# A change to a kernel

A Trainium2 kernel in raw Bass. Each change is traced through the code before it is run; then its result is given, and at the end why.

## The inputs

From the reference program:

~~~python
kernel_name = 'mk_early_fusion_d4_tok_img256_r4_555438'
~~~

The reference program's inputs, by name, type and shape:

~~~text
x: float32 [4, 1, 128, 512]
txt: float32 [4, 512, 64]
L0_tok_W: float32 [64, 64]
L0_tok_b: float32 [64]
L0_tok_pos_embed: float32 [1, 1024, 64]
L0_attn_Wq: float32 [64, 64]
L0_attn_bq: float32 [64]
L0_attn_Wk: float32 [64, 64]
L0_attn_bk: float32 [64]
L0_attn_Wv: float32 [64, 64]
L0_attn_bv: float32 [64]
L0_ffn_Wr: float32 [64, 8]
L0_ffn_br: float32 [8]
L0_ffn_W1: float32 [8, 64, 128]
L0_ffn_b1: float32 [8, 128]
L0_ffn_W2: float32 [8, 128, 64]
L0_ffn_b2: float32 [8, 64]
L0_ffn_gamma: float32 [64]
L0_ffn_beta: float32 [64]
L1_attn_w_qkv: float32 [192, 64]
L1_attn_b_qkv: float32 [192]
L1_attn_w_proj: float32 [64, 64]
L1_attn_b_proj: float32 [64]
L1_ffn_route_id: int32 [64]
L1_ffn_Wi: float32 [128, 64]
L1_ffn_bi: float32 [128]
L1_ffn_Wr: float32 [2, 16, 128, 128]
L1_ffn_br: float32 [2, 16, 128]
L1_ffn_Ws: float32 [2, 1, 128, 128]
L1_ffn_bs: float32 [2, 1, 128]
L1_ffn_Wo: float32 [64, 128]
L1_ffn_bo: float32 [64]
L2_attn_W: float32 [64, 64]
L2_attn_b: float32 [64]
L2_ffn_router_w: float32 [32, 64]
L2_ffn_router_b: float32 [32]
L2_ffn_W1: float32 [32, 64, 16]
L2_ffn_b1: float32 [32, 16]
L2_ffn_W2: float32 [32, 16, 64]
L2_ffn_b2: float32 [32, 64]
L3_attn_ln_gamma: float32 [64]
L3_attn_ln_beta: float32 [64]
L3_attn_Wq: float32 [64, 64]
L3_attn_bq: float32 [64]
L3_attn_Wk: float32 [64, 64]
L3_attn_bk: float32 [64]
L3_attn_Wv: float32 [64, 64]
L3_attn_bv: float32 [64]
L3_attn_Wpos: float32 [64, 64]
L3_attn_u_bias: float32 [4, 16]
L3_attn_v_bias: float32 [4, 16]
L3_attn_Wout: float32 [64, 64]
L3_attn_bout: float32 [64]
L3_ffn_ln1_w: float32 [64]
L3_ffn_ln2_w: float32 [64]
L3_ffn_wq: float32 [64, 64]
L3_ffn_wk: float32 [32, 64]
L3_ffn_wv: float32 [32, 64]
L3_ffn_wo: float32 [64, 64]
L3_ffn_router_w: float32 [8, 64]
L3_ffn_w1: float32 [8, 170, 64]
L3_ffn_w2: float32 [8, 64, 170]
L3_ffn_w3: float32 [8, 170, 64]
~~~

## The kernel

This version passes the check below. Parts that the changes do not touch are left out, as marked.

~~~python
import concourse.bass as bass
from concourse import mybir
from contextlib import ExitStack
import numpy as np
F32 = mybir.dt.float32
I32 = mybir.dt.int32
F32R = mybir.dt.float32r
BF16 = mybir.dt.bfloat16
ALU = mybir.AluOpType
ACT = mybir.ActivationFunctionType
AX = mybir.AxisListType
B, D, P = 4, 64, 128
NP_, NT = 1024, 512
S = NP_ + NT
T = S // P
TP = NP_ // P
NB = S // 512
E0, F0 = 8, 128
E1, HID1, GRP = 16, 128, 96
NG = S // GRP
GPB = 4
E2, H2 = 32, 16
C2 = E2 * H2 // P
HEADS, DH = 4, 16
E3, HC3 = 8, 85
TOPK = 64
CHUNKS, PER_CHUNK = 16, 16
CAND_OPS = 3 * CHUNKS
BIG = float(2.0 ** 100)
NEG = -4e30
LN_EPS, RMS_EPS = 1e-5, 1e-6
CAP0 = float(-(-(B * S * 5 // 4) // E0))
ENGINES = 4
SIGNALS = {
    "embed": {"pool_step": 1, "rstd_ready": 2, "xt_copied": 3, "emb_psum": 1, "xt_psum": 3, "q_psum": 3, "k_psum": 3,
        "v_psum": 2, "vec_step": 13, "var_ready": 2, "normed": 1},
    "attn0": {"probs_ready": 12, "pt_by_act": 24, "scores_ready": 12, "pt_psum": 36, "ctx_ready": 12,
        "max_ready": 12, "pt_by_vec": 12, "vec_step": 12, "ctx_copied": 12},
    "mean0": {"rstd_ready": 2, "mean_psum": 1, "logit_psum": 1, "vec_step": 12, "var_ready": 2, "normed": 1,
        "mean_ready": 1},
    "route0": {"exp_out": 3, "vec_step": 33, "exp_in": 3},
    "moe0": {"rstd_ready": 4, "xt_copied": 3, "hid_ready": 6, "xt_psum": 3, "hid_psum": 6, "out_psum": 2,
        "vec_step": 43, "var_ready": 4, "normed": 1, "weights_ready": 1},
    "qkv1": {"weights_spread": 4, "rstd_ready": 2, "xt_copied": 3, "high_ready": 12, "xt_psum": 3, "stack_psum": 12,
        "v_psum": 2, "vec_step": 12, "var_ready": 2, "normed": 1, "low_ready": 12},
    "attn1": {"probs_ready": 24, "pt_by_act": 48, "scores_ready": 24, "pt_psum": 72, "ctx_ready": 24,
        "max_ready": 24, "pt_by_vec": 24, "vec_step": 24, "ctx_copied": 24},
    "moe1": {"rstd_ready": 2, "xt_copied": 6, "hid_ready": 3, "expert_ready": 8, "xt_psum": 6, "proj_psum": 2,
        "hid_psum": 3, "expert_psum": 8, "out_psum": 2, "bias_ready": 1, "vec_step": 15, "var_ready": 2, "normed": 1},
    "sim2": {"pool_step": 1, "rstd_ready": 3, "xt_copied": 6, "xt_psum": 6, "v_psum": 2, "vec_step": 16,
        "var_ready": 3, "normed": 2},
    "attn2": {"row_copied": 12, "probs_ready": 12, "pt_by_act": 36, "scores_ready": 12, "unsure_summed": 12,
        "pt_psum": 36, "ctx_ready": 12, "cand_step": 576, "vec_step": 264, "unsure_ready": 12, "sparse_ready": 12,
        "ctx_copied": 12},
    "moe2": {"rstd_ready": 2, "xt_copied": 6, "hid_ready": 12, "xt_psum": 6, "logit_psum": 1, "hid_psum": 12,
        "out_psum": 2, "vec_step": 18, "var_ready": 2, "normed": 2},
    "rel3a": {"pool_step": 7, "upper_cleared": 1, "rstd_ready": 4, "rot_used": 6, "xt_copied": 3, "qv_ready": 6,
        "content_ready": 6, "xt_psum": 3, "v_psum": 2, "q_psum": 6, "k_psum": 6, "rot_psum": 6, "vec_step": 27,
        "bias_ready": 1, "var_ready": 4, "normed": 1, "v_copied": 1, "k_copied": 6, "rot_ready": 6},
    "attn3a": {"queries_alone": 24, "probs_ready": 24, "pt_by_act": 48, "scores_ready": 24, "side_ready": 24,
        "pt_psum": 72, "ctx_ready": 24, "vec_step": 48, "side_read": 24, "max_ready": 24, "pt_by_vec": 24,
        "ctx_copied": 24},
    "rel3b": {"pool_step": 6, "rot_used": 6, "qv_ready": 6, "content_ready": 6, "q_psum": 6, "k_psum": 6,
        "rot_psum": 6, "k_copied": 6, "rot_ready": 6},
    "attn3b": {"queries_alone": 24, "probs_ready": 24, "pt_by_act": 48, "scores_ready": 24, "side_ready": 24,
        "pt_psum": 72, "ctx_ready": 24, "vec_step": 48, "side_read": 24, "max_ready": 24, "pt_by_vec": 24,
        "ctx_copied": 24},
    "rope4": {"rstd_ready": 4, "xt_copied": 6, "xt_psum": 6, "proj_psum": 2, "qkv_psum": 3, "turned_ready": 3,
        "high_ready": 3, "low_ready": 3, "spread_ready": 3, "stack_psum": 18, "stack_by_act": 9, "stack_by_vec": 9, "rows_cleared": 4,
        "vec_step": 24, "var_ready": 4, "normed": 1},
    "attn4": {"part_ready": 64, "part_read": 64, "shift_ready": 3, "shift_psum": 3, "shift_by_act": 6, "shift_by_vec": 6,
# ... lines 72 to 77 left out
def const_layout():
    return [
        ("ident", P, P), ("mask_low", P, P), ("mask_line", P, P + 1),
        ("mean", P, P), ("half", P, 2 * T), ("iota8", P, 8), ("iota32", P, 32),
        ("tok_w", 65, D), ("pos", P, TP * D),
# ... lines 83 to 95 left out
CONST_AT = {}
# ... lines 97 to 100 left out
CONST_COLS = _at
EXPERT_AT = CONST_AT["w1_4"][1]
SETUP_AT = CONST_AT["rope_c"][1]
class Ledger:
    def __init__(self, nc, ctx):
        self.nc, self.seen = nc, {}
        names = ["phase_left", "res_free"] + sorted({n for p in SIGNALS.values() for n in p})
        self.sems = {n: ctx.enter_context(nc.semaphore(n)) for n in names}
        self.pass_ended, self.pass_opened, self.turn = (ctx.enter_context(nc.semaphore(n))
                                                        for n in ("pass_ended", "pass_opened", "turn"))
    def phases(self, phase):
        return [p for p in PLAN if phase in p][0]
    def before(self, phase, name):
        phases = self.phases(phase)
        return sum(SIGNALS[p].get(name, 0) for p in phases[:phases.index(phase)])
    def ended(self, phase):
        return (self.phases(phase).index(phase) + 1) * ENGINES
    def end_pass(self, eng, passes):
        eng.drain().then_inc(self.pass_ended, 1)
        if eng is self.nc.gpsimd:
            eng.wait_ge(self.pass_ended, passes * (ENGINES + 1))
            eng.sem_inc(self.turn, 1)
            nums = sorted(s.num for s in self.sems.values())
            assert nums == list(range(nums[0], nums[0] + len(nums)))
            eng.sem_clear(range(nums[0], nums[0] + len(nums)))
            eng.drain().then_inc(self.pass_opened, 1)
        else:
            eng.wait_ge(self.pass_opened, passes)
            eng.sem_inc(self.turn, 1)
class Phase:
    def __init__(self, ledger, name):
        self.led, self.name, self.mine = ledger, name, {}
    def mark(self, name):
        self.mine[name] = self.mine.get(name, 0) + 1
        seen = self.led.seen.setdefault(self.name, {})
        seen[name] = seen.get(name, 0) + 1
        return self.led.sems[name], 1
    def after(self, name, k):
        return self.led.sems[name], self.led.before(self.name, name) + k
    def own(self, name):
        return self.after(name, self.mine[name])
    def leave(self, eng):
        eng.drain().then_inc(self.led.sems["phase_left"], 1)
        eng.wait_ge(self.led.sems["phase_left"], self.led.ended(self.name))
PLAN = [
    ["embed", "attn0", "mean0"],
# ... lines 147 to 150 left out
def units_of(kind):
    heads = {"attn0": [0], "attn1": [0, 1], "attn2": [0], "attn3a": [0, 1], "attn3b": [2, 3]}[kind]
    return [(h, q) for h in heads for q in range(T)]
def build(nc, consts, patches, txt, route, w_route, pe_low, pe_up, out):
    with ExitStack() as ctx:
        def sb(name, shape, dt=F32):
            return ctx.enter_context(nc.sbuf_tensor(name, shape, dt))
        cst = sb("cst", [P, EXPERT_AT])
        with nc.sbuf_tensor("experts_in", [P, SETUP_AT - EXPERT_AT], F32) as experts_in:
# ... lines 160 to 170 left out
        with nc.sbuf_tensor("qlo", [P, 2, S], F32) as qlo, nc.sbuf_tensor("qup", [P, 2, S], F32) as qup:
# ... lines 172 to 187 left out
        negmax = sb("negmax", [P, 48])
        rowsum = sb("rowsum", [P, 48])
        qz = sb("qz", [P, HEADS, 2, P])
        rinv = sb("rinv", [P, 48])
        lg0 = sb("lg0", [P, B, E0])
        r0 = sb("r0", [P, 8, B, E0])
        r0s = sb("r0s", [P, 8, B])
        oh0 = sb("oh0", [P, B, 2 * E0])
        wt0 = sb("wt0", [P, B, 2 * E0])
        ohb = sb("ohb", [P, 2 * E0])
        wtb = sb("wtb", [P, 2 * E0])
        mean_t = sb("mean_t", [P, P])
        w1s = sb("w1s", [P, 2, F0])
        w2s = sb("w2s", [P, 2, D])
        b2s = sb("b2s", [P, 2, D])
        bias1 = sb("bias1", [P, 2, NG])
        bias3 = sb("bias3", [80, HEADS])
        lg = sb("lg", [P, 5, T * E3])
        wt4 = sb("wt4", [P, T, E3])
        route_sb = sb("route_sb", [1, B * NG], I32)
        ps = ctx.enter_context(nc.psum_tensor("ps", [P, 8, 512], F32))
        xp = qup[0:65, 0, 0:NP_]
        txt_in = qup[:, 1, 0:(T - TP) * D].rearrange("p (t d) -> p t d", d=D)
        prob = big[:, 0:2 * S].rearrange("p (s n) -> p s n", s=2)
        pt = big[:, 2 * S:4 * S].rearrange("p (s g n) -> p s g n", s=2, g=NB)
        hid = big[:, :].rearrange("p (c n) -> p c n", c=4)
        xt2 = qup[:, 0, :]
# ... lines 215 to 234 left out
        def K(name):
            rows, at, cols = CONST_AT[name]
            return cst[0:rows, at:at + cols]
        def W(name):
            _, at, cols = CONST_AT[name]
            return cst[:, at:at + cols]
        STACK_BANKS = (0, 1, 2, 3, 7)
        ident = K("ident")
# ... lines 243 to 253 left out
        def dsem(name):
            return ctx.enter_context(nc.semaphore(name))
# ... lines 256 to 262 left out
        CONST_DMAS = 16 * 8
        def chain(ph, eng):
            def link(ins):
                ins.then_inc(*ph.mark("vec_step"))
                eng.wait_ge(*ph.own("vec_step"))
            return link
        def pool_chain(ph, pool):
            def link(ins):
                ins.then_inc(*ph.mark("pool_step"))
                pool.wait_ge(*ph.own("pool_step"))
            return link
        def bc(ap, shape):
            return ap.unsqueeze(2).to_broadcast(shape)
        def per_token(ap):
            return ap.unsqueeze(1).to_broadcast([P, T, D])
        def norm_vec(ph, dve, src, dst, n, centre=True, eps=LN_EPS):
            done = [0, 0]
            tiles_of = [slice(0, T // 2), slice(T // 2, T)]
            def in_turn(step):
                for k, t in enumerate(tiles_of):
                    if done[k]:
                        dve.wait_ge(*ph.after("vec_step", done[k]))
                    step(t).then_inc(*ph.mark("vec_step"))
                    done[k] = ph.mine["vec_step"]
            def each(ap, t):
                return bc(ap[:, t], [P, T // 2, D])
# ... lines 289 to 305 left out
        def norm_pool(ph, pool, n):
            for k, t in enumerate((slice(0, T // 2), slice(T // 2, T))):
                pool.wait_ge(*ph.after("var_ready", 2 * n - 1 + k))
                nc.gpsimd.tensor_tensor(st[:, 4, t], st[:, 3, t], K("half")[:, t], ALU.pow).then_inc(*ph.mark("rstd_ready"))
                pool.wait_ge(*ph.own("rstd_ready"))
        def clear_upper(ph, pool):
            nc.gpsimd.memset(qlo[D:P, :, :], 0.0).then_inc(*ph.mark("pool_step"))
            pool.wait_ge(*ph.own("pool_step"))
        def ready_vec(ph, dve, name="normed"):
            nc.vector.tensor_copy(st[:, 15, 0:1], st[:, 4, 0:1]).then_inc(*ph.mark(name))
        def keep_clock(bank, n):
            for _ in range(n):
                nc.tensor.matmul(ps[:, bank, :], ident, K("pos"), start=True, stop=True)
        def transpose_pe(ph, src, banks, width=D):
            for t in range(T):
                ins = nc.tensor.transpose(ps[0:width, banks[t // 4], (t % 4) * P:(t % 4 + 1) * P], src[:, t, :], ident)
                if t % 4 == 3:
                    ins.then_inc(*ph.mark("xt_psum"))
        def transpose_act(ph, act, dst, banks, n0=0, width=D):
            for j in range(NB):
                act.wait_ge(*ph.after("xt_psum", n0 + j + 1))
                nc.scalar.copy(dst[0:width, 512 * j:512 * (j + 1)], ps[0:width, banks[j], :]).then_inc(*ph.mark("xt_copied"))
        def rows_pe(ph, w, src, banks, name, n=D):
            for t in range(T):
                ins = nc.tensor.matmul(ps[:, banks[t // 6], (t % 6) * n:(t % 6 + 1) * n], src[:, t * P:(t + 1) * P], w,
                                       start=True, stop=True)
                if t % 6 == 5:
                    ins.then_inc(*ph.mark(name))
        def rows_bank(banks, i, n=D):
            return ps[:, banks[i], 0:6 * n].rearrange("p (t d) -> p t d", d=n)
# ... lines 336 to 347 left out
        def qkv_act(ph, act):
            transpose_act(ph, act, xt, [0, 1, 2])
            for j in range(NB):
                act.wait_ge(*ph.after("k_psum", j + 1))
                nc.scalar.copy(kt[0:D, 512 * j:512 * (j + 1)], ps[0:D, (6 + j) % 8, :])
        def qkv_vec(ph, dve, scale):
            for j in range(NB):
                dve.wait_ge(*ph.after("q_psum", j + 1))
                nc.vector.tensor_scalar(qt[0:D, 512 * j:512 * (j + 1)], ps[0:D, 3 + j, :], scale, None, ALU.mult)
            for i in range(2):
                dve.wait_ge(*ph.after("v_psum", i + 1))
                nc.vector.tensor_copy(v[:, 6 * i:6 * i + 6, :], rows_bank([1, 2], i))
        def stack_blocks():
            return [(hd, j, w) for hd in range(2) for j in range(NB) for w in range(2)]
        def stack_pool(ph, pool):
            for w, name in enumerate(("q1", "k1")):
                for hd in range(2):
                    nc.gpsimd.tensor_copy(spread[:, w, hd, :, :],
                                          W(name)[:, 32 * hd:32 * hd + 32].unsqueeze(1).to_broadcast([P, 4, 32]))\
                        .then_inc(*ph.mark("weights_spread"))
                    pool.wait_ge(*ph.own("weights_spread"))
# ... lines 369 to 381 left out
        def stack_act(ph, act):
            transpose_act(ph, act, xt, [0, 1, 2])
            for i, (hd, j, w) in enumerate(stack_blocks()):
                act.wait_ge(*ph.after("stack_psum", i + 1))
                nc.scalar.activation((q_stack, k_stack)[w][:, hd, 512 * j:512 * (j + 1)].bitcast(F32R), ps[:, 3 + i % 5, :],
                                     ACT.Identity, scale=(float(32 ** -0.5), 1.0)[w]).then_inc(*ph.mark("high_ready"))
        def stack_vec(ph, dve):
            for i, (hd, j, w) in enumerate(stack_blocks()):
                dve.wait_ge(*ph.after("high_ready", i + 1))
                for a, b in (((64, 128),), ((32, 64), (96, 128)))[w]:
                    part = (q_stack, k_stack)[w][a:b, hd, 512 * j:512 * (j + 1)]
                    ins = nc.vector.scalar_tensor_tensor(part.bitcast(F32R), ps[a:b, 3 + i % 5, :],
                                                         (float(32 ** -0.5), 1.0)[w], part, ALU.mult, ALU.subtract)
                ins.then_inc(*ph.mark("low_ready"))
            for i in range(2):
                dve.wait_ge(*ph.after("v_psum", i + 1))
                nc.vector.tensor_copy(v[:, 6 * i:6 * i + 6, :], rows_bank([1, 2], i))
        def tiles(kind, q):
            return T
        def groups(kind, q):
            return -(-tiles(kind, q) // 4)
        def before_groups(kind, u):
            return sum(groups(kind, q) for _, q in units_of(kind)[:u])
        def slot_of(kind, u):
            return 0 if kind == "attn2" else u % 2
        def early(kind):
            return kind in ("attn0", "attn1")
        def copier(kind, g):
            return "pt_by_vec" if kind != "attn2" and g == 1 else "pt_by_act"
        def copied(kind, u, g):
            name = copier(kind, g)
            last = sum(copier(kind, i) == name for i in range(g + 1))
            return name, last + sum(copier(kind, i) == name for _, q in units_of(kind)[:u] for i in range(groups(kind, q)))
        def context_of(kind, hd):
            w, at = {"attn0": (D, 0), "attn1": (32, 32 * hd), "attn2": (D, 0)}.get(
                kind, (DH, DH * hd))
            return ps[:, 7, 448 + at:448 + at + w]
        def alone(kind):
            return kind.startswith("attn3")
        def head_rows(kind, hd):
            return (2, slice(64, 80)) if kind.startswith("attn3") else (hd, slice(32 * hd, 32 * hd + 32))
        def attn_pool(ph, pool, kind):
            link = pool_chain(ph, pool)
            for u, (hd, q) in enumerate(units_of(kind)):
                slot, rows = head_rows(kind, hd)
                if u >= 2:
                    pool.wait_ge(*ph.after("side_ready" if kind.startswith("attn3") else "scores_ready", u - 1))
                src = qlo[rows, hd % 2, :] if kind.startswith("attn3") else qt[rows, :]
                nc.gpsimd.tensor_copy(qz[rows, slot, u % 2, :], src[:, q * P:(q + 1) * P]).then_inc(*ph.mark("queries_alone"))
                pool.wait_ge(*ph.own("queries_alone"))
        def attn_pe(ph, pe, kind):
            units = units_of(kind)
            def scores(u, j):
                hd, q = units[u]
                if u >= len(units) or 4 * j >= tiles(kind, q):
                    return
                if j == 0 and u >= 2:
                    pe.wait_ge(*ph.after("row_copied" if kind == "attn2" else "probs_ready", u - 1))
                bank = ps[:, 3 * (u % 2) + j, :]
                lo, hi = 4 * j, min(4 * j + 4, tiles(kind, q))
                qs = slice(q * P, (q + 1) * P)
                if kind.startswith("attn3"):
                    s = hd % 2
                    cut = min(max(q, lo), hi)
                    parts = [(lo, cut, qlo, klo), (cut, hi, qup, kup)]
                    parts = [(a, b, qq, kk) for a, b, qq, kk in parts if a < b]
                    for a, b, qq, kk in parts:
                        ins = nc.tensor.matmul(bank[:, (a - lo) * P:(b - lo) * P], qq[:, s, qs], kk[:, s, a * P:b * P],
                                               start=True, stop=True)
                elif kind == "attn1":
                    ins = nc.tensor.matmul(bank, q_stack[:, hd, qs].bitcast(F32R), k_stack[:, hd, lo * P:hi * P].bitcast(F32R),
                                           start=True, stop=True)
                else:
                    qq = qt[:, qs]
                    if alone(kind):
                        pe.wait_ge(*ph.after("queries_alone", u + 1))
                        qq = qz[:, hd, u % 2, :]
                    ins = nc.tensor.matmul(bank[:, 0:(hi - lo) * P], qq, kt[:, lo * P:hi * P], start=True, stop=True)
                if hi == tiles(kind, q):
                    ins.then_inc(*ph.mark("scores_ready"))
            def side(u):
                hd, q = units[u]
                s = hd % 2
                if u >= 2:
                    pe.wait_ge(*ph.after("ctx_copied", u - 1))
                qs = slice(q * P, (q + 1) * P)
                n = min(P + 1, S - q * P)
                nc.tensor.matmul(ps[:, 7, 0:P], qlo[:, s, qs], klo[:, s, qs], start=True, stop=True)
                pe.wait_ge(*ph.after("queries_alone", u + 1))
                nc.tensor.matmul(ps[:, 7, P:P + n], qz[:, 2, u % 2, :], klo[:, s, q * P:q * P + n], start=True, stop=True)\
                    .then_inc(*ph.mark("side_ready"))
            def turn(u, g):
                if g == 0:
                    pe.wait_ge(*ph.after("probs_ready", u + 1))
                if g > 0:
                    pe.wait_ge(*ph.after(*copied(kind, u, g - 1)))
                elif u > 0:
                    pe.wait_ge(*ph.after(*copied(kind, u - 1, groups(kind, units[u - 1][1]) - 1)))
                n = min(4, tiles(kind, units[u][1]) - 4 * g)
                for i in range(n):
                    ins = nc.tensor.transpose(ps[:, 6, i * P:(i + 1) * P], prob[:, slot_of(kind, u), (4 * g + i) * P:(4 * g + i + 1) * P],
                                              ident)
                ins.then_inc(*ph.mark("pt_psum"))
            def context(u, g):
                hd, q = units[u]
                pe.wait_ge(*ph.after(*copied(kind, u, g)))
                if g == 0:
                    if u > 0:
                        pe.wait_ge(*ph.after("ctx_copied", u))
                    if kind.startswith("attn3") and u + 1 < len(units):
                        pe.wait_ge(*ph.after("side_read", u + 2))
                n = tiles(kind, q)
                for i in range(4 * g, min(4 * g + 4, n)):
                    ins = nc.tensor.matmul(ps[:, 7, 448:448 + D], pt[:, slot_of(kind, u), g, (i % 4) * P:(i % 4 + 1) * P],
                                           v[:, i, :], start=(i == 0), stop=(i == n - 1))
                if g == groups(kind, q) - 1:
                    ins.then_inc(*ph.mark("ctx_ready"))
            for u in (0, 1):
                for j in range(NB):
                    scores(u, j)
            if kind.startswith("attn3"):
                side(0)
            for u in range(len(units)):
                more = groups(kind, units[u][1])
                ahead = u + 2 < len(units)
                if kind == "attn2":
                    for j in range(NB if ahead else 0):
                        scores(u + 2, j)
                    ahead = False
                    pe.wait_ge(*ph.after("unsure_ready", u + 1))
                    nc.tensor.matmul(ps[:, 7, 0:1], K("mean"), unsure, start=True, stop=True).then_inc(*ph.mark("unsure_summed"))
                turn(u, 0)
                if ahead:
                    scores(u + 2, 0)
                if kind.startswith("attn3") and u + 1 < len(units):
                    if u == 0:
                        pe.wait_ge(*ph.after("side_read", 1))
                    else:
                        pe.wait_ge(*ph.after("ctx_copied", u))
                    side(u + 1)
                if more > 1:
                    turn(u, 1)
                context(u, 0)
                if ahead:
                    scores(u + 2, 1)
                if more > 2:
                    turn(u, 2)
                if more > 1:
                    context(u, 1)
                if ahead:
                    scores(u + 2, 2)
                if more > 2:
                    context(u, 2)
        def copy_group(ph, eng, kind, u, g, copy):
            q = units_of(kind)[u][1]
            n = min(4, tiles(kind, q) - 4 * g) * P
            eng.wait_ge(*ph.after("pt_psum", before_groups(kind, u) + g + 1))
            if u >= 2 or (u == 1 and kind == "attn2"):
                eng.wait_ge(*ph.after("ctx_ready", u if kind == "attn2" else u - 1))
            copy(pt[:, slot_of(kind, u), g, 0:n], ps[:, 6, 0:n]).then_inc(*ph.mark(copier(kind, g)))
        def attn_act(ph, act, kind):
            units = units_of(kind)
            def exps(u):
                q = units[u][1]
                n = tiles(kind, q) * P
                if kind == "attn2":
                    act.wait_ge(*ph.after("sparse_ready", u + 1))
                    src, bias = sparse, 0.0
                else:
                    act.wait_ge(*ph.after("max_ready", u + 1))
                    src = ps[:, 3 * (u % 2):3 * (u % 2) + NB, :].rearrange("p b n -> p (b n)")[:, 0:n]
                    bias = negmax[:, u:u + 1]
                if kind == "attn2" and u >= 1:
                    act.wait_ge(*ph.after("pt_psum", before_groups(kind, u)))
                elif u >= 2:
                    act.wait_ge(*ph.after("pt_psum", before_groups(kind, u - 1)))
                nc.scalar.activation(prob[:, slot_of(kind, u), 0:n], src, ACT.Exp, bias=bias,
                                     accum_out=rowsum[:, u:u + 1]).then_inc(*ph.mark("probs_ready"))
            def copy_row(u):
                act.wait_ge(*ph.after("scores_ready", u + 1))
                if u >= 2:
                    act.wait_ge(*ph.after("sparse_ready", u - 1))
                nc.scalar.copy(row_copy[u % 2], ps[:, 3 * (u % 2):3 * (u % 2) + NB, :].rearrange("p b n -> p (b n)"))\
                    .then_inc(*ph.mark("row_copied"))
            if kind == "attn2":
                copy_row(0)
                copy_row(1)
            else:
                exps(0)
            for u in range(len(units)):
                if kind == "attn2":
                    if u + 2 < len(units):
                        copy_row(u + 2)
                    exps(u)
                for g in range(groups(kind, units[u][1])):
                    if copier(kind, g) == "pt_by_act":
                        copy_group(ph, act, kind, u, g, nc.scalar.copy)
                    if g == 0 and u + 1 < len(units) and kind != "attn2" and not kind.startswith("attn3"):
                        exps(u + 1)
                if u + 1 < len(units) and kind.startswith("attn3"):
                    exps(u + 1)
        def attn_vec(ph, dve, kind, dest):
# ... lines 584 to 599 left out
            def place_side(u):
                hd, q = units[u]
                flat = ps[:, 3 * (u % 2):3 * (u % 2) + NB, :].rearrange("p b n -> p (b n)")
                dve.wait_ge(*ph.after("scores_ready", u + 1))
                dve.wait_ge(*ph.after("side_ready", u + 1))
                m = min(P + 1, S - q * P)
                link(nc.vector.copy_predicated(flat[:, q * P:(q + 1) * P], K("mask_low").bitcast(I32), ps[:, 7, 0:P]))
                ins = nc.vector.copy_predicated(flat[:, q * P:q * P + m], K("mask_line")[:, 0:m].bitcast(I32),
                                                ps[:, 7, P:P + m])
                ins.then_inc(*ph.mark("side_read"))
                dve.wait_ge(*ph.own("side_read"))
            def maxima(u):
                hd, q = units[u]
                n = tiles(kind, q) * P
                flat = ps[:, 3 * (u % 2):3 * (u % 2) + NB, :].rearrange("p b n -> p (b n)")
                if kind != "attn2":
                    dve.wait_ge(*ph.after("scores_ready", u + 1))
                if kind == "attn2":
                    row, cand_c = row_copy[u % 2], cand[u % 2].rearrange("p (c k) -> p c k", c=CHUNKS)
                    ahead = u + 1 < len(units)
                    def beside(step):
                        if ahead and step == 4:
                            dve.wait_ge(*ph.after("row_copied", u + 2))
                        if ahead and step >= 4:
                            for i in range(4 * (step - 4), 4 * (step - 3)):
                                candidates(u + 1, i)
                    src = cand[u % 2]
                    for r in range(TOPK // 8):
                        nc.vector.max(top8[:, r, :], src).then_inc(*ph.mark("vec_step"))
                        k = ph.mine["vec_step"]
                        beside(2 * r)
                        dve.wait_ge(*ph.after("vec_step", k))
                        nc.vector.match_replace(cand_left, top8[:, r, :], src, -4.0).then_inc(*ph.mark("vec_step"))
                        k = ph.mine["vec_step"]
                        beside(2 * r + 1)
                        dve.wait_ge(*ph.after("vec_step", k))
                        src = cand_left
                    link(nc.vector.max(top8[:, TOPK // 8, :], src))
                    last = top8[:, TOPK // 8 - 1, 7:8]
                    if u >= 1:
                        dve.wait_ge(*ph.after("probs_ready", u))
                    link(nc.vector.tensor_reduce(limit, cand_c[:, :, PER_CHUNK - 1], AX.X, ALU.max))
                    link(nc.vector.tensor_tensor(limit, limit, top8[:, TOPK // 8, 0:1], ALU.max))
                    nc.vector.tensor_tensor(unsure, limit, last, ALU.is_ge).then_inc(*ph.mark("unsure_ready"))
                    link(nc.vector.scalar_tensor_tensor(sparse, row, last, row, ALU.is_ge, ALU.mult))
                    dve.wait_ge(*ph.after("unsure_summed", u + 1))
                    link(nc.vector.tensor_scalar(unsure_any, ps[0:1, 7, 0:1], 0.0, None, ALU.is_gt))
                    any_row = dve.value_load(unsure_any, min_val=0, max_val=1)
                    with dve.If(any_row > 0):
                        src = row
                        for r in range(TOPK // 8):
                            nc.vector.max(top8[:, r, :], src)
                            dve.drain()
                            nc.vector.match_replace(sparse, top8[:, r, :], src, -4.0)
                            dve.drain()
                            src = sparse
                        nc.vector.scalar_tensor_tensor(sparse, sparse, -3.0, row, ALU.is_lt, ALU.mult)
                        dve.drain()
                    nc.vector.tensor_copy(limit, last).then_inc(*ph.mark("sparse_ready"))
                    return
                nc.vector.tensor_reduce(negmax[:, u:u + 1], flat[:, 0:n], AX.X, ALU.max, negate=True)\
                    .then_inc(*ph.mark("max_ready"))
            if kind == "attn2":
                dve.wait_ge(*ph.after("row_copied", 1))
                for i in range(CAND_OPS):
                    candidates(0, i)
                dve.wait_ge(*ph.own("cand_step"))
            if kind.startswith("attn3"):
                place_side(0)
            maxima(0)
            if early(kind):
                maxima(1)
            for u in range(len(units)):
                hd, q = units[u]
                if u + 1 < len(units):
                    if kind.startswith("attn3"):
                        place_side(u + 1)
                    elif not early(kind):
                        maxima(u + 1)
                for g in range(groups(kind, q)):
                    if copier(kind, g) == "pt_by_vec":
                        copy_group(ph, dve, kind, u, g, nc.vector.tensor_copy)
                if u + 1 < len(units) and kind.startswith("attn3"):
                    maxima(u + 1)
                if u + 2 < len(units) and early(kind):
                    maxima(u + 2)
                dve.wait_ge(*ph.after("probs_ready", u + 1))
                link(nc.vector.reciprocal(rinv[:, u:u + 1], rowsum[:, u:u + 1]))
                dve.wait_ge(*ph.after("ctx_ready", u + 1))
                dest(u, hd, q, context_of(kind, hd), rinv[:, u:u + 1]).then_inc(*ph.mark("ctx_copied"))
        def q4(e):
            return (q_stack, q_more)[e // 2][:, e % 2, :]
        def k4(g):
            return k_stack[:, g, :]
        def parts4(jb):
            return [(hd, 4 * jb + i, lo, min(lo + 8, 4 * jb + i + 1))
                    for i in range(4) for hd in range(HEADS) for lo in range(0, 4 * jb + i + 1, 8)]
        def parts_before(jb):
            return sum(len(parts4(i)) for i in range(jb))
        def steps4(jb):
            return 4 * (jb + 1)
        def cross_before(jb):
            return sum(HEADS * steps4(i) for i in range(jb))
        def reach(jb, kt):
            return max(0, kt - 4 * jb) * P
# ... lines 705 to 721 left out
            def shifts(jb):
                pe.wait_ge(*ph.after("shift_ready", jb + 1))
                if jb >= 2:
                    pe.wait_ge(*ph.after("ctx_written", jb - 1))
                for i in range(4):
                    ins = nc.tensor.matmul(ps[:, 4, i * P:(i + 1) * P], shift[:, i, :], ident, start=True, stop=True)
                ins.then_inc(*ph.mark("shift_psum"))
# ... lines 729 to 745 left out
            def weigh(jb, kt):
                n = cross_before(jb) + HEADS * kt
                off = reach(jb, kt)
                if kt == 0 and jb >= 1:
                    pe.wait_ge(*ph.after("sums_copied", jb))
                pe.wait_ge(*ph.after("cross_done", n + HEADS))
                for hd in range(HEADS):
                    ins = nc.tensor.matmul(ps[32 * hd:32 * hd + 32, 7, off:512], v4[:, kt, hd // 2, :],
                                           weight[:, (n + hd) % 8, off:512], start=(kt == 0), stop=(kt == steps4(jb) - 1))
                if kt == steps4(jb) - 1:
                    ins.then_inc(*ph.mark("sums_ready"))
            def turn_back(jb):
                pe.wait_ge(*ph.after("sums_copied", jb + 1))
                if jb >= 1:
                    pe.wait_ge(*ph.after("ctx_written", jb))
                if jb + 1 < NB:
                    pe.wait_ge(*ph.after("shift_by_act", 2 * (jb + 2)))
                    pe.wait_ge(*ph.after("shift_by_vec", 2 * (jb + 2)))
                for i in range(4):
                    ins = nc.tensor.transpose(ps[:, 4, i * P:(i + 1) * P], sums[:, i * P:(i + 1) * P], ident)
                ins.then_inc(*ph.mark("turn_psum"))
# ... lines 767 to 786 left out
            def shift_rows(jb):
                act.wait_ge(*ph.after("shift_psum", jb + 1))
                for hd in (0, 1):
                    nc.scalar.copy(q4(hd)[64:66, 512 * jb:512 * (jb + 1)].bitcast(F32R), ps[32 * hd:32 * hd + 2, 4, :])\
                        .then_inc(*ph.mark("shift_by_act"))
# ... lines 792 to 806 left out
        def causal_vec(ph, dve):
            link = chain(ph, dve)
            def give(jb):
                dve.wait_ge(*ph.after("turn_psum", jb + 1))
                out4 = ps[:, 4, :].rearrange("p (t e d) -> p t e d", t=4, e=HEADS)
                scale = rinv[:, 0:16].rearrange("p (t e) -> p t e", e=HEADS)
                link(nc.vector.reciprocal(scale, out4[:, :, :, DH]))
                nc.vector.tensor_tensor(ctxt[:, 4 * jb:4 * jb + 4, :].rearrange("p t (e d) -> p t e d", e=HEADS),
                                        out4[:, :, :, 0:DH], scale.unsqueeze(3).to_broadcast([P, 4, HEADS, DH]), ALU.mult)\
                    .then_inc(*ph.mark("ctx_written"))
# ... lines 817 to 840 left out
        def add_to_h(u, hd, q, o, r):
            return nc.vector.scalar_tensor_tensor(h[:, q, :], o, r, h[:, q, :], ALU.mult, ALU.add)
        def to_ctxt(w):
            def put(u, hd, q, o, r):
                return nc.vector.tensor_scalar(ctxt[:, q, w * hd:w * hd + w], o, r, None, ALU.mult)
            return put
        def top2_onehots(link, src, oh1, oh2, tmp, m, iota, shape):
            for oh, s in ((oh1, src), (oh2, tmp)):
                link(nc.vector.tensor_reduce(m, s, AX.X, ALU.max))
                link(nc.vector.tensor_tensor(oh, s, bc(m, shape), ALU.is_equal))
                link(nc.vector.tensor_tensor(oh, oh, iota, ALU.mult))
                link(nc.vector.tensor_reduce(m, oh, AX.X, ALU.max))
                link(nc.vector.tensor_tensor(oh, oh, bc(m, shape), ALU.is_equal))
                if oh is oh1 and oh2 is not None:
                    link(nc.vector.scalar_tensor_tensor(tmp, oh, -BIG, src, ALU.mult, ALU.add))
                if oh2 is None:
                    return
# ... lines 858 to 870 left out
            def load_tokens(b):
                sp.dma_start(xp, patches[bass.ds(b, 1), :, :].rearrange("a p n -> (a p) n")).then_inc(patches_in, 16)
                sp.dma_start(txt_in, txt[bass.ds(b, 1), :, :].rearrange("a (t p) d -> (a p) t d", p=P)).then_inc(patches_in, 16)
            def load_experts(b):
                for g in range(NG):
                    e = sp.value_load(route_sb[0:1, bass.ds(b * NG + g, 1)], min_val=0, max_val=E1 - 1)
                    for layer in range(2):
                        sp.dma_start(rw[:, layer, g, :], w_route[layer, bass.ds(e, 1), :, :].rearrange("a p n -> (a p) n"))\
                            .then_inc(weights_in, 16)
# ... lines 880 to 892 left out
            def store_row(b):
                sp.wait_ge(led.sems["phase_left"], led.ended("moe4"))
                sp.dma_start(out[bass.ds(b, 1), :, :].rearrange("a (t p) d -> (a p) t d", p=P), res[:, :, :])\
                    .then_inc(stored, 16)
# ... lines 897 to 988 left out
        def _(act):
# ... lines 990 to 1006 left out
            with act.Fori(0, B) as b:
# ... lines 1008 to 1086 left out
                for i in range(0, 6 * NB, 2):
# ... lines 1088 to 1090 left out
                    nc.scalar.activation(dst[0:64, 512 * j:512 * (j + 1)].bitcast(F32R), ps[0:64, STACK_BANKS[i % 5], :],
                                         ACT.Identity, scale=0.25 if e < HEADS else 1.0).then_inc(*ph.mark("stack_by_act"))
                ph.leave(act)
                ph = Phase(led, "attn4")
# ... lines 1095 to 1350 left out
        @block.vector
        def _(dve):
            dve.wait_ge(consts_in, CONST_DMAS)
            for layer in range(2):
                nc.vector.tensor_tensor(wsi[:, layer, :], wsi[:, layer, :], ident, ALU.add)
            nc.vector.memset(w_qkv4[:, :], 0.0)
            nc.vector.tensor_copy(ident_b[:, :], ident)
            nc.vector.tensor_scalar(future_b[:, :], setup_in[:, 2 * S + 544:2 * S + 544 + P].bitcast(I32), NEG, None, ALU.mult)
            nc.vector.drain()
            at = 2 * S
            for n, (heads, step, to) in enumerate(((HEADS, 1, 0), (2, 2, 64))):
                w = setup_in[0:64, at + 256 * n:at + 256 * n + P].rearrange("p (e z) -> p e z", z=32 * step)
                nc.vector.tensor_copy(w_qkv4[0:64, to:to + DH * heads].rearrange("p (e d) -> p e d", d=DH), w[:, :, 0:DH])
            nc.vector.tensor_copy(w_qkv4[0:64, 96:P], setup_in[0:64, at + 512:at + 544])
            dve.wait_ge(tables_psum, 1)
            for k in range(2):
                nc.vector.tensor_copy(rope_t[:, k, :, :], ps[:, 1 + k, 0:T * DH].rearrange("p (t d) -> p t d", d=DH))
            dve.drain().then_inc(tables_copied, 1)
            rough = big[:, 0:SETUP_AT - EXPERT_AT]
            nc.vector.tensor_copy(rough.bitcast(F32R), experts_in[:, :])
            nc.vector.drain()
            nc.vector.tensor_tensor(experts[D:P, :].bitcast(F32R), experts_in[D:P, :], rough[D:P, :], ALU.subtract)
            nc.vector.tensor_copy(experts[0:D, :].bitcast(F32R), experts_in[0:D, :])
# ... lines 1374 to 1438 left out
            with dve.Fori(0, B) as b:
# ... lines 1440 to 1592 left out
                for i in range(1, 6 * NB, 2):
# ... lines 1594 to 1596 left out
                    nc.vector.tensor_scalar(dst[0:64, 512 * j:512 * (j + 1)].bitcast(F32R), ps[0:64, STACK_BANKS[i % 5], :],
                                            0.25 if e < HEADS else 1.0, None, ALU.mult).then_inc(*ph.mark("stack_by_vec"))
                ph.leave(dve)
                ph = Phase(led, "attn4")
# ... lines 1601 to 1621 left out
                L = [lg[:, i, :].rearrange("p (t e) -> p t e", e=E3) for i in range(5)]
# ... lines 1623 to 1644 left out
                def mix(j):
                    dve.wait_ge(*ph.after("down_psum", E3 * (j + 1)))
                    if j == 0:
                        dve.wait_ge(led.sems["res_free"], 1)
                    for t in range(4):
                        tt = 4 * j + t
                        link(nc.vector.tensor_tensor(moe_w.rearrange("p (e d) -> p e d", e=E3),
                                                     ps[:, 4 + t, :].rearrange("p (e d) -> p e d", e=E3),
                                                     bc(wt4[:, tt, :], [P, E3, D]), ALU.mult))
                        link(nc.vector.tensor_reduce(sq[:, tt, :], moe_w.rearrange("p (e d) -> p d e", e=E3), AX.X, ALU.add))
                        nc.vector.tensor_tensor(res[:, tt, :], sq[:, tt, :], y[:, tt, :], ALU.add).then_inc(*ph.mark("mixed"))
# ... lines 1656 to 1689 left out
    def pe(pos):
        t = np.zeros((D, len(pos)))
        t[0::2], t[1::2] = np.sin(w[:, None] * pos), np.cos(w[:, None] * pos)
        return t
# ... lines 1694 to 1700 left out
    for hd in range(HEADS):
# ... lines 1702 to 1706 left out
    def aug(w, bias):
        return np.concatenate([w.T, bias[None, :]], 0)
    def rep(vec):
        return np.repeat(vec.reshape(1, -1), P, 0)
# ... lines 1711 to 1739 left out
    for hd in range(HEADS):
# ... lines 1741 to 1767 left out
    for name, (rows, at, cols) in CONST_AT.items():
# ... lines 1769 to 1776 left out
def kernel(**inputs):
# ... lines 1778 to 1784 left out
    args = {k[3:]: nc.dram_tensor(k, a.shape, _mybir.dt.from_np(a.dtype), kind="ExternalInput").ap() for k, a in arrays.items()}
    out = nc.dram_tensor("out_dram", (B, S, D), F32, kind="ExternalOutput").ap()
# ... lines 1787 to 1790 left out
~~~

## The check

Each version is built for the chip and then run in the instruction-level simulator with its race detector on. The run must end, and the outputs must be finite and agree with the reference within bounds. A version can fail by a data race, a semaphore race, a deadlock, NaN or inf, wrong values, a read of memory that it has not written, or a refusal by the build. The simulator fills memory that was never written with NaN and refuses most reads of bytes that still belong to an earlier tile. The race detector takes semaphore waits and drains, with what follows from them, as order. Queue order serves between TensorE's matmuls and transposes, except in the row-tile case below; on another engine it does not order a compute instruction's write after an earlier compute instruction's read, whatever the distance. It also counts as data races, when nothing orders them, two engines on one PSUM bank and 32-partition quadrant, reads included; two matmuls from different row tiles of one tiling mode into one bank and quadrant; and two Pool instructions in which different Q7 cores both read or both write the same 16 partitions, the cores being counted from each operand's start partition. A wait on an engine's compute instruction covers its earlier compute instructions. Most reads of SBUF or PSUM bytes last written under another tensor's name are refused, padding included.

## Change 1, to the kernel above

~~~diff
--- before.py
+++ after.py
@@ -34,7 +34,7 @@
 SIGNALS = {
     "embed": {"pool_step": 1, "rstd_ready": 2, "xt_copied": 3, "emb_psum": 1, "xt_psum": 3, "q_psum": 3, "k_psum": 3,
         "v_psum": 2, "vec_step": 13, "var_ready": 2, "normed": 1},
-    "attn0": {"probs_ready": 12, "pt_by_act": 24, "scores_ready": 12, "pt_psum": 36, "ctx_ready": 12,
+    "attn0": {"strips_ready": 12, "strips_copied": 12, "probs_ready": 12, "pt_by_act": 24, "scores_ready": 12, "pt_psum": 36, "ctx_ready": 12,
         "max_ready": 12, "pt_by_vec": 12, "vec_step": 12, "ctx_copied": 12},
     "mean0": {"rstd_ready": 2, "mean_psum": 1, "logit_psum": 1, "vec_step": 12, "var_ready": 2, "normed": 1,
         "mean_ready": 1},
@@ -43,7 +43,7 @@
         "vec_step": 43, "var_ready": 4, "normed": 1, "weights_ready": 1},
     "qkv1": {"weights_spread": 4, "rstd_ready": 2, "xt_copied": 3, "high_ready": 12, "xt_psum": 3, "stack_psum": 12,
         "v_psum": 2, "vec_step": 12, "var_ready": 2, "normed": 1, "low_ready": 12},
-    "attn1": {"probs_ready": 24, "pt_by_act": 48, "scores_ready": 24, "pt_psum": 72, "ctx_ready": 24,
+    "attn1": {"strips_ready": 24, "strips_copied": 24, "probs_ready": 24, "pt_by_act": 48, "scores_ready": 24, "pt_psum": 72, "ctx_ready": 24,
         "max_ready": 24, "pt_by_vec": 24, "vec_step": 24, "ctx_copied": 24},
     "moe1": {"rstd_ready": 2, "xt_copied": 6, "hid_ready": 3, "expert_ready": 8, "xt_psum": 6, "proj_psum": 2,
         "hid_psum": 3, "expert_psum": 8, "out_psum": 2, "bias_ready": 1, "vec_step": 15, "var_ready": 2, "normed": 1},
@@ -57,12 +57,12 @@
     "rel3a": {"pool_step": 7, "upper_cleared": 1, "rstd_ready": 4, "rot_used": 6, "xt_copied": 3, "qv_ready": 6,
         "content_ready": 6, "xt_psum": 3, "v_psum": 2, "q_psum": 6, "k_psum": 6, "rot_psum": 6, "vec_step": 27,
         "bias_ready": 1, "var_ready": 4, "normed": 1, "v_copied": 1, "k_copied": 6, "rot_ready": 6},
-    "attn3a": {"queries_alone": 24, "probs_ready": 24, "pt_by_act": 48, "scores_ready": 24, "side_ready": 24,
+    "attn3a": {"strips_ready": 24, "strips_copied": 24, "queries_alone": 24, "probs_ready": 24, "pt_by_act": 48, "scores_ready": 24, "side_ready": 24,
         "pt_psum": 72, "ctx_ready": 24, "vec_step": 48, "side_read": 24, "max_ready": 24, "pt_by_vec": 24,
         "ctx_copied": 24},
     "rel3b": {"pool_step": 6, "rot_used": 6, "qv_ready": 6, "content_ready": 6, "q_psum": 6, "k_psum": 6,
         "rot_psum": 6, "k_copied": 6, "rot_ready": 6},
-    "attn3b": {"queries_alone": 24, "probs_ready": 24, "pt_by_act": 48, "scores_ready": 24, "side_ready": 24,
+    "attn3b": {"strips_ready": 24, "strips_copied": 24, "queries_alone": 24, "probs_ready": 24, "pt_by_act": 48, "scores_ready": 24, "side_ready": 24,
         "pt_psum": 72, "ctx_ready": 24, "vec_step": 48, "side_read": 24, "max_ready": 24, "pt_by_vec": 24,
         "ctx_copied": 24},
     "rope4": {"rstd_ready": 4, "xt_copied": 6, "xt_psum": 6, "proj_psum": 2, "qkv_psum": 3, "turned_ready": 3,
@@ -197,6 +197,8 @@
         ohb = sb("ohb", [P, 2 * E0])
         wtb = sb("wtb", [P, 2 * E0])
         mean_t = sb("mean_t", [P, P])
+        strips = sb("strips", [P, 2, P])
+        fold = {32: sb("fold32", [P, 32]), 64: sb("fold64", [P, 64])}
         w1s = sb("w1s", [P, 2, F0])
         w2s = sb("w2s", [P, 2, D])
         b2s = sb("b2s", [P, 2, D])
@@ -415,7 +417,9 @@
         def context_of(kind, hd):
             w, at = {"attn0": (D, 0), "attn1": (32, 32 * hd), "attn2": (D, 0)}.get(
                 kind, (DH, DH * hd))
-            return ps[:, 7, 448 + at:448 + at + w]
+            return ps[:, 7, 448 + (at if kind == "attn2" else 0):448 + (at if kind == "attn2" else 0) + w]
+        def strip_width(kind):
+            return D if kind == "attn0" else 32
         def alone(kind):
             return kind.startswith("attn3")
         def head_rows(kind, hd):
@@ -462,8 +466,6 @@
             def side(u):
                 hd, q = units[u]
                 s = hd % 2
-                if u >= 2:
-                    pe.wait_ge(*ph.after("ctx_copied", u - 1))
                 qs = slice(q * P, (q + 1) * P)
                 n = min(P + 1, S - q * P)
                 nc.tensor.matmul(ps[:, 7, 0:P], qlo[:, s, qs], klo[:, s, qs], start=True, stop=True)
@@ -482,27 +484,45 @@
                     ins = nc.tensor.transpose(ps[:, 6, i * P:(i + 1) * P], prob[:, slot_of(kind, u), (4 * g + i) * P:(4 * g + i + 1) * P],
                                               ident)
                 ins.then_inc(*ph.mark("pt_psum"))
-            def context(u, g):
+            def context_2(u, g):
+                pe.wait_ge(*ph.after(*copied(kind, u, g)))
+                if g == 0 and u > 0:
+                    pe.wait_ge(*ph.after("ctx_copied", u))
+                for i in range(4 * g, 4 * g + 4):
+                    ins = nc.tensor.matmul(ps[:, 7, 448:448 + D], pt[:, slot_of(kind, u), g, (i % 4) * P:(i % 4 + 1) * P],
+                                           v[:, i, :], start=(i == 0), stop=(i == T - 1))
+                if g == NB - 1:
+                    ins.then_inc(*ph.mark("ctx_ready"))
+            def context(u):
                 hd, q = units[u]
-                pe.wait_ge(*ph.after(*copied(kind, u, g)))
-                if g == 0:
-                    if u > 0:
-                        pe.wait_ge(*ph.after("ctx_copied", u))
-                    if kind.startswith("attn3") and u + 1 < len(units):
-                        pe.wait_ge(*ph.after("side_read", u + 2))
-                n = tiles(kind, q)
-                for i in range(4 * g, min(4 * g + 4, n)):
-                    ins = nc.tensor.matmul(ps[:, 7, 448:448 + D], pt[:, slot_of(kind, u), g, (i % 4) * P:(i % 4 + 1) * P],
-                                           v[:, i, :], start=(i == 0), stop=(i == n - 1))
-                if g == groups(kind, q) - 1:
-                    ins.then_inc(*ph.mark("ctx_ready"))
+                w = strip_width(kind)
+                n = P // w
+                for g in range(NB):
+                    pe.wait_ge(*ph.after(*copied(kind, u, g)))
+                if u > 0:
+                    pe.wait_ge(*ph.after("ctx_copied", u))
+                if kind.startswith("attn3"):
+                    pe.wait_ge(*ph.after("side_read", min(u + 3, len(units))))
+                at = {"attn0": 0, "attn1": 32 * hd}.get(kind, 32 * (hd // 2))
+                for i in range(T):
+                    s = i % n
+                    ins = nc.tensor.matmul(ps[w * s:w * s + w, 7, 264:264 + P], v[:, i, at:at + w],
+                                           pt[:, u % 2, i // 4, (i % 4) * P:(i % 4 + 1) * P],
+                                           start=(i < n), stop=(i >= T - n), skip_group_check=True)
+                ins.then_inc(*ph.mark("strips_ready"))
+            def join(u):
+                hd, q = units[u]
+                w = strip_width(kind)
+                pe.wait_ge(*ph.after("strips_copied", u + 1))
+                side = fold[w][:, DH * (hd % 2):DH * (hd % 2) + DH] if kind.startswith("attn3") else fold[w][:, :]
+                nc.tensor.matmul(context_of(kind, hd), strips[:, u % 2, :], side, start=True, stop=True)\
+                    .then_inc(*ph.mark("ctx_ready"))
             for u in (0, 1):
                 for j in range(NB):
                     scores(u, j)
             if kind.startswith("attn3"):
                 side(0)
             for u in range(len(units)):
-                more = groups(kind, units[u][1])
                 ahead = u + 2 < len(units)
                 if kind == "attn2":
                     for j in range(NB if ahead else 0):
@@ -514,30 +534,35 @@
                 if ahead:
                     scores(u + 2, 0)
                 if kind.startswith("attn3") and u + 1 < len(units):
-                    if u == 0:
-                        pe.wait_ge(*ph.after("side_read", 1))
-                    else:
-                        pe.wait_ge(*ph.after("ctx_copied", u))
+                    pe.wait_ge(*ph.after("side_read", u + 1))
+                    if u >= 2:
+                        pe.wait_ge(*ph.after("ctx_copied", u - 1))
                     side(u + 1)
-                if more > 1:
-                    turn(u, 1)
-                context(u, 0)
+                turn(u, 1)
+                if kind == "attn2":
+                    context_2(u, 0)
+                elif u > 0:
+                    context(u - 1)
                 if ahead:
                     scores(u + 2, 1)
-                if more > 2:
-                    turn(u, 2)
-                if more > 1:
-                    context(u, 1)
+                turn(u, 2)
+                if kind == "attn2":
+                    context_2(u, 1)
+                elif u > 0:
+                    join(u - 1)
                 if ahead:
                     scores(u + 2, 2)
-                if more > 2:
-                    context(u, 2)
+                if kind == "attn2":
+                    context_2(u, 2)
+            if kind != "attn2":
+                context(len(units) - 1)
+                join(len(units) - 1)
         def copy_group(ph, eng, kind, u, g, copy):
             q = units_of(kind)[u][1]
             n = min(4, tiles(kind, q) - 4 * g) * P
             eng.wait_ge(*ph.after("pt_psum", before_groups(kind, u) + g + 1))
             if u >= 2 or (u == 1 and kind == "attn2"):
-                eng.wait_ge(*ph.after("ctx_ready", u if kind == "attn2" else u - 1))
+                eng.wait_ge(*(ph.after("ctx_ready", u) if kind == "attn2" else ph.after("strips_ready", u - 1)))
             copy(pt[:, slot_of(kind, u), g, 0:n], ps[:, 6, 0:n]).then_inc(*ph.mark(copier(kind, g)))
         def attn_act(ph, act, kind):
             units = units_of(kind)
@@ -669,6 +694,17 @@
             maxima(0)
             if early(kind):
                 maxima(1)
+            def take(u):
+                dve.wait_ge(*ph.after("strips_ready", u + 1))
+                if u >= 2:
+                    dve.wait_ge(*ph.after("ctx_ready", u - 1))
+                nc.vector.tensor_copy(strips[:, u % 2, :], ps[:, 7, 264:264 + P]).then_inc(*ph.mark("strips_copied"))
+            def give(u):
+                hd, q = units[u]
+                dve.wait_ge(*ph.after("probs_ready", u + 1))
+                link(nc.vector.reciprocal(rinv[:, u:u + 1], rowsum[:, u:u + 1]))
+                dve.wait_ge(*ph.after("ctx_ready", u + 1))
+                dest(u, hd, q, context_of(kind, hd), rinv[:, u:u + 1]).then_inc(*ph.mark("ctx_copied"))
             for u in range(len(units)):
                 hd, q = units[u]
                 if u + 1 < len(units):
@@ -679,14 +715,19 @@
                 for g in range(groups(kind, q)):
                     if copier(kind, g) == "pt_by_vec":
                         copy_group(ph, dve, kind, u, g, nc.vector.tensor_copy)
+                if kind != "attn2" and u > 0:
+                    take(u - 1)
                 if u + 1 < len(units) and kind.startswith("attn3"):
                     maxima(u + 1)
                 if u + 2 < len(units) and early(kind):
                     maxima(u + 2)
-                dve.wait_ge(*ph.after("probs_ready", u + 1))
-                link(nc.vector.reciprocal(rinv[:, u:u + 1], rowsum[:, u:u + 1]))
-                dve.wait_ge(*ph.after("ctx_ready", u + 1))
-                dest(u, hd, q, context_of(kind, hd), rinv[:, u:u + 1]).then_inc(*ph.mark("ctx_copied"))
+                if kind == "attn2":
+                    give(u)
+                elif u > 0:
+                    give(u - 1)
+            if kind != "attn2":
+                take(len(units) - 1)
+                give(len(units) - 1)
         def q4(e):
             return (q_stack, q_more)[e // 2][:, e % 2, :]
         def k4(g):
@@ -1354,6 +1395,9 @@
             for layer in range(2):
                 nc.vector.tensor_tensor(wsi[:, layer, :], wsi[:, layer, :], ident, ALU.add)
             nc.vector.memset(w_qkv4[:, :], 0.0)
+            nc.vector.tensor_tensor(fold[64][:, :], ident[:, 0:D], ident[:, D:P], ALU.add)
+            nc.vector.drain()
+            nc.vector.tensor_tensor(fold[32][:, :], fold[64][:, 0:32], fold[64][:, 32:64], ALU.add)
             nc.vector.tensor_copy(ident_b[:, :], ident)
             nc.vector.tensor_scalar(future_b[:, :], setup_in[:, 2 * S + 544:2 * S + 544 + P].bitcast(I32), NEG, None, ALU.mult)
             nc.vector.drain()
~~~

### Trace

1. The hunks, in order.
 - SIGNALS: `strips_ready` and `strips_copied` are added, 12 each for attn0 and 24 each for attn1, attn3a and attn3b.
 - SBUF: `strips` [128,2,128] and `fold` of widths 32 and 64 are added.
 - `context_of`: every kind now starts at column 448 of bank 7; `strip_width` is new.
 - `side`: its `ctx_copied` wait is removed.
 - `context` is split into `context_2` (attn2), a transposed `context` (bank 7, columns 264:392) and `join` (columns 448 on).
 - PE loop: context and join of unit u-1 run inside iteration u, with a tail for the last unit.
 - `copy_group`: the reuse wait becomes `strips_ready`, u-1.
 - DVE: `take` and `give` are added, one unit late, with a tail.
 - Setup: fold[64] and fold[32] are computed.

2. Are the counts right? `context` runs for u-1 at u=1..11 plus the tail, 12 in attn0 and 24 in the others. `take` and `give` have the same trips. `join` marks `ctx_ready` 12 or 24 times, as declared. `vec_step` in attn0 stays one reciprocal per unit, 12; attn3 has 24 mask links and 24 reciprocals, 48. attn2 marks no strips, and none is declared. The ledger creates its semaphores in one run, so two more names keep the numbers consecutive.

3. Is the algebra right? For attn0 w=64, n=2, T=12: tiles 0,2,..,10 accumulate in partitions 0..63 and 1,3,..,11 in 64..127. For w=32, n=4: strip s takes tiles s, s+4, s+8. The product `v[:, i, at:at+w]`.T @ pt gives [w,128], features by queries. `join` computes strips.T @ fold. fold[64][p,d] is 1 where p mod 64 = d; adding its halves gives p mod 32 = d. The sum over strips comes out as [queries, w]. In attn3 `at` = 32*(hd//2), and fold columns 16*(hd%2) to +16 pick the head: hd=3 takes v columns 32..63, then the upper 16, which are 48..63 = DH*3. In attn1 `at` = 32*hd. The result starts at column 448 with width 64, 32 or 16, exactly what `context_of` reads.

4. Do the interleaved groups destroy each other's written bits? `start=(i < n)` is set once per strip. The Trainium skill's PSUM page says that a first matmul clears the bank only on the quadrants it writes. Strips use quadrants {0,1},{2,3} for w=64 and one quadrant each for w=32, so strip 1's start leaves strip 0's bits. No side or join matmul lies between the twelve. All have K=128, hence one row tile; different column tiles in one bank are allowed. `take` reads all 128 partitions, every one written.

5. Operands: pt and v were already one fp32 matmul's operands and now swap roles; M is at most 64 and N is 128. Output starts are 0/64 or 0/32/64/96. `take` is a PSUM to SBUF copy of fp32 by DVE. `join` has K=128, M=128, N up to 64, all from SBUF. Columns in bank 7: side up to 257, strips 264..391, result 448..511; 512 is the bank end. `side` inside `join` is a local and does not disturb the function `side` outside it.

6. attn0 by hand for a cycle. PE at u=0: turn(0,0), scores(2,0), turn(0,1), scores(2,1), turn(0,2), scores(2,2). DVE at u=0: copy g1, then maxima(2), which waits for `scores_ready` 3, reachable. PE at u=1: turns 0 and 1, context(0), turn(1,2), then join(0) on `strips_copied` 1. DVE at u=1: copy g1 on `pt_psum` 5 (turn(1,1), before context), take(0), maxima(3) on scores(3,2), which follows join(0) and needs only take(0), then give(0). At u=5: context(4) waits for `ctx_copied` 4 = give(3), the end of DVE iteration 4; that give needed join(3), from PE iteration 4. The tail context(11) waits for give(10), at the end of DVE iteration 11; take(11), join(11) and give(11) follow in turn. ACT's exps(u+1) needs maxima(u+1), issued in DVE iteration u-1. No cycle. attn1 is the same with 24.

7. attn3 by hand. side(0), place_side(0), maxima(0), exps(0). PE u=0: side(1) after `side_read` 1; no context. DVE u=0: place_side(1), copy g1, maxima(1). PE u=1: side(2) after `side_read` 2, turn(1,1), context(0) after `side_read` 3. DVE u=1: place_side(2) needs scores_ready 3 and side_ready 3, both issued before context(0). Then copy g1, take(0), maxima(2), give(0) against join(0). At u=10: side(11) waits for `ctx_copied` 9 = give(8), the end of DVE iteration 9; context(9) waits for `side_read` 12 = place_side(11). At u=23 there is no side and context(22) waits for min(25,24)=24; the tail context(23) also takes 24. No cycle.

8. The removed wait: can side overwrite bank 7 while DVE reads there? DVE reads it in place_side, take and give. side(u+1) waits for `side_read` u+1, covering place_side(u), and for u>=2 `ctx_copied` u-1, covering give(u-2) and the earlier take(u-2). At u=1 no take has been enabled, since context(0) comes after side(2). Context(u-1) waits for give(u-2) and place_side(u+1). join(u-1) waits for take(u-1); DVE then touches bank 7 only in give(u-1), which waits for that join. After give(u-1) comes place_side(u+2), waiting for side(u+2); and side(u+2) itself waits for `ctx_copied` u = give(u-1). Every PE and DVE pair on bank 7 is ordered.

9. Buffer reuse. pt slot u%2: copy_group(u) waits for `strips_ready` u-1, which is context(u-2), the last reader of that slot. It was issued in PE iteration u-1, before turn(u,g), so nothing blocks. strips slot: take(u) for u>=2 waits for `ctx_ready` u-1 = join(u-2). prob reuse still hangs on `pt_psum` and its reads are unchanged. rinv and rowsum have one column per unit, and the link orders the reciprocal before dest.

10. attn2: `context_2` has the old waits and 4 tiles per group; T-1=11 closes the group. Turns and contexts come in the old order, and groups is always 3. `give(u)` sits where the old four lines did, with at=0. The `unsure` matmul in bank 7 column 0 still follows `unsure_ready`, and context_2 at g=0 keeps `ctx_copied` u; the next unit's matmul comes after context_2 in program. Unchanged in effect.

11. fold: DVE waits for `consts_in` before ident is read; a drain separates fold[64]'s write from its read. PE reads fold only after `strips_copied`, a later DVE completion, so both writes are covered. Inputs of both adds start at partition 0. strips is written by take before join reads it.

12. Space grows by 1024 + 128 + 256 = 1408 bytes per partition. The allocations in lines 160 to 170 and 172 to 187 and the constant layout are left out, so neither the total nor the overlay of `experts_in` can be formed. The new names are allocated after those scoped blocks, among small persistent tensors. The printed lines show no overlap, though a setup-time write into fold would be exposed to one.

13. Weighing: no fault follows from the printed lines. The riskiest new access is side(u+1) writing bank 7 with its old wait gone; `pe.wait_ge(*ph.after("ctx_copied", u - 1))` under `if u >= 2`, with `side_read` u+1, closes it. What remains is the unseen SBUF layout and how the builder takes the `skip_group_check` argument. The forecast is a pass.

Verdict before the run: it passes the check (chance of passing: 86 in 100).

### Result

The version passed the check. It also gave the right result on a Trainium2 chip.

## Why change 1 passed

A near version failed with a data race:

~~~text
PsumBankConflict: PSUM bank conflict (core 0): DVE READ(ps) and the earlier PE WRITE(ps) both use PSUM bank 7, partitions 0-31, and nothing orders them: the earlier instruction is PE instruction #140 and engine DVE is only synchronized with PE instructions through #120.
Prior Instruction I-3014 :  PE Matmult out=[dt.float32@ps_set+3848:[[4096, 64], [1, 128]]] in=[dt.float32@big_set+5888:[[6144, 128], [1, 128]], dt.float32@v_set+640:[[768, 128], [1, 64]]] start_tensor_calc=False stop_tensor_calc=True tile_size=(128, 64) tile_position=(0, 0) 
[cut]
~~~

From that version to this one:

~~~diff
--- before.py
+++ after.py
@@ -501,5 +501,7 @@
                     pe.wait_ge(*ph.after(*copied(kind, u, g)))
                 if u > 0:
-                    pe.wait_ge(*ph.after("strips_copied", u))
+                    pe.wait_ge(*ph.after("ctx_copied", u))
+                if kind.startswith("attn3"):
+                    pe.wait_ge(*ph.after("side_read", min(u + 3, len(units))))
                 at = {"attn0": 0, "attn1": 32 * hd}.get(kind, 32 * (hd // 2))
                 for i in range(T):
@@ -513,6 +515,4 @@
                 w = strip_width(kind)
                 pe.wait_ge(*ph.after("strips_copied", u + 1))
-                if u > 0:
-                    pe.wait_ge(*ph.after("ctx_copied", u))
                 side = fold[w][:, DH * (hd % 2):DH * (hd % 2) + DH] if kind.startswith("attn3") else fold[w][:, :]
                 nc.tensor.matmul(context_of(kind, hd), strips[:, u % 2, :], side, start=True, stop=True)\
@@ -536,4 +536,6 @@
                 if kind.startswith("attn3") and u + 1 < len(units):
                     pe.wait_ge(*ph.after("side_read", u + 1))
+                    if u >= 2:
+                        pe.wait_ge(*ph.after("ctx_copied", u - 1))
                     side(u + 1)
                 turn(u, 1)
~~~

Bank 7 now holds the transposed strips (columns 264 to 391) and the joined result (from column 448). It could most easily have broken where PE writes strips for unit u while DVE still reads unit u-1's result. Different columns do not help: the Trainium skill's PSUM page sets the rule per bank and 32-partition quadrant, reads included.

`context` keeps this right: `pe.wait_ge(*ph.after("ctx_copied", u))` holds its matmuls until give(u-1) has read the result.

The near version waited there only for `strips_copied` u, which is take(u-1). Its `ctx_copied` wait stood in `join`, after the strip matmuls. The message's write starts at ps+3848, which is 7*512+264, with 64 columns of tile and `start` False, `stop` True. That is a w=64 strip matmul, so attn0. v offset 640 gives i=10, and big offset 5888 gives pt slot 1, so an odd unit. The DVE read is not named; it is likely `give` reading `context_of`, unordered with that write.

In attn3 the `side_read` wait in `context` orders the strip matmuls after the place_side reads already due, and `ctx_copied` u-1 before `side(u+1)` orders its writes after give(u-2). Removing either alone was not run.

The trace in hindsight. Step 8 decided it: "Context(u-1) waits for give(u-2)" is the wait that the near version lacked, and step 6 showed with real counts that it makes no cycle. Step 13 named the side write in attn3 as the riskiest access, while the near version failed on the strip write in attn0, which step 8 had also closed. Step 12 rested on left-out allocations, and step 13 left open the layout and the builder's view of `skip_group_check`; the build and the passing run settle both for the checker, and the correct chip result agrees.

To carry over. When a kernel's PE work is delayed by one unit and two results share a PSUM bank and 32-partition quadrant, check that each PE write to that bank and quadrant, whatever its columns, waits for the other engine's last read there, at the first write and not at a later one.
